# Bounding the number of indirect gathers that the Pool queue keeps outstanding for the embedding rows of slots 1 to 7

A Trainium2 kernel in raw Bass, reviewed for correctness before it was run.

## The reference

~~~python
import numpy as np
import jax
import jax.numpy as jnp
def _softmax(x, axis=-1):
    return jax.nn.softmax(x, axis=axis)
def _gelu(x):
    return jax.nn.gelu(x, approximate=True)
def _silu(x):
    return jax.nn.silu(x)
def _sigmoid(x):
    return jax.nn.sigmoid(x)
def _layernorm(x, axis=-1, eps=1e-05):
    m = jnp.mean(x, axis=axis, keepdims=True)
    v = jnp.var(x, axis=axis, keepdims=True)
    return (x - m) / jnp.sqrt(v + eps)
def _scatter_add(tgt, idx, src, axis=0):
    return tgt.at[idx].add(src)
def _segment_sum(src, seg, n):
    return jax.ops.segment_sum(src, seg, n)
kernel_name = 'mk_dlrm_tower_d1_rec_r8_a2825f'
def setup_inputs(seed: int=0):
    np.random.seed(seed)
    _w = jnp.asarray
    def _rec_inputs():
        import jax
        import jax.numpy as jnp
        _tk = jax.random.key(seed)
        dense_ctx = jax.random.normal(jax.random.fold_in(_tk, 190), (512, 16), jnp.float32)
        ids = jnp.stack([jax.random.randint(jax.random.fold_in(_tk, 200 + f), (512,), 0, v, jnp.int32) for f, v in enumerate([1250, 1250, 1250, 1250, 1000, 12500, 1250, 1000])], axis=1)
        tbl_0 = 0.05 * jax.random.normal(jax.random.fold_in(_tk, 500 + 0), (1250, 1024), jnp.float32)
        tbl_1 = 0.05 * jax.random.normal(jax.random.fold_in(_tk, 500 + 1), (1250, 1024), jnp.float32)
        tbl_2 = 0.05 * jax.random.normal(jax.random.fold_in(_tk, 500 + 2), (1250, 1024), jnp.float32)
        tbl_3 = 0.05 * jax.random.normal(jax.random.fold_in(_tk, 500 + 3), (1250, 1024), jnp.float32)
        tbl_4 = 0.05 * jax.random.normal(jax.random.fold_in(_tk, 500 + 4), (1000, 1024), jnp.float32)
        tbl_5 = 0.05 * jax.random.normal(jax.random.fold_in(_tk, 500 + 5), (12500, 1024), jnp.float32)
        tbl_6 = 0.05 * jax.random.normal(jax.random.fold_in(_tk, 500 + 6), (1250, 1024), jnp.float32)
        tbl_7 = 0.05 * jax.random.normal(jax.random.fold_in(_tk, 500 + 7), (1000, 1024), jnp.float32)
        _rk = jax.random.fold_in(_tk, 7)
        W_top1 = 0.0310087 * jax.random.normal(jax.random.fold_in(_tk, 801), (1040, 512), jnp.float32)
        W_top2 = 0.0441942 * jax.random.normal(jax.random.fold_in(_tk, 802), (512, 256), jnp.float32)
        W_top3 = 0.0625 * jax.random.normal(jax.random.fold_in(_tk, 803), (256, 1), jnp.float32)
        b_top1 = jnp.zeros((512,), jnp.float32)
        b_top2 = jnp.zeros((256,), jnp.float32)
        return (dense_ctx, ids, tbl_0, tbl_1, tbl_2, tbl_3, tbl_4, tbl_5, tbl_6, tbl_7, W_top1, b_top1, W_top2, b_top2, W_top3)
    dense_ctx, ids, tbl_0, tbl_1, tbl_2, tbl_3, tbl_4, tbl_5, tbl_6, tbl_7, W_top1, b_top1, W_top2, b_top2, W_top3 = _rec_inputs()
    def _L0_rec_setup():
        import jax, jax.numpy as jnp
        import numpy as np
        B, F, H = (1024, 8, 1024)
        def _linear_params(key, fan_in, fan_out):
            kw, kb = jax.random.split(key)
            w = jax.random.normal(kw, (fan_in, fan_out), dtype=jnp.float32) * 0.02
            b = jax.random.normal(kb, (fan_out,), dtype=jnp.float32) * 0.02
            return (w, b)
        key = jax.random.key(seed)
        ks = jax.random.split(key, 7)
        field_vectors = jax.random.normal(ks[0], (B, F, H), dtype=jnp.float32)
        Wn1, bn1 = _linear_params(ks[1], H, H)
        Wn2, bn2 = _linear_params(ks[2], H, H)
        Wa1, ba1 = _linear_params(ks[3], 2 * H, H)
        Wa2, ba2 = _linear_params(ks[4], H, H)
        Wo1, bo1 = _linear_params(ks[5], 2 * H, H)
        Wo2, bo2 = _linear_params(ks[6], H, H)
        not_idx = jnp.array([2, 3], dtype=jnp.int64)
        and_pairs = jnp.array([[0, 1], [2, 3]], dtype=jnp.int64)
        or_pairs = jnp.array([[4, 5]], dtype=jnp.int64)
        return {'field_vectors': field_vectors, 'Wn1': Wn1, 'bn1': bn1, 'Wn2': Wn2, 'bn2': bn2, 'Wa1': Wa1, 'ba1': ba1, 'Wa2': Wa2, 'ba2': ba2, 'Wo1': Wo1, 'bo1': bo1, 'Wo2': Wo2, 'bo2': bo2, 'not_idx': not_idx, 'and_pairs': and_pairs, 'or_pairs': or_pairs}
    _L0_rec_all = _L0_rec_setup()
    _L0_rec_in = {k: v for k, v in _L0_rec_all.items() if k in ('Wn1', 'bn1', 'Wn2', 'bn2', 'Wa1', 'ba1', 'Wa2', 'ba2', 'Wo1', 'bo1', 'Wo2', 'bo2', 'not_idx', 'and_pairs', 'or_pairs')}
    del _L0_rec_all
    return {'dense_ctx': dense_ctx, 'ids': ids, 'tbl_0': tbl_0, 'tbl_1': tbl_1, 'tbl_2': tbl_2, 'tbl_3': tbl_3, 'tbl_4': tbl_4, 'tbl_5': tbl_5, 'tbl_6': tbl_6, 'tbl_7': tbl_7, 'W_top1': W_top1, 'b_top1': b_top1, 'W_top2': W_top2, 'b_top2': b_top2, 'W_top3': W_top3, 'L0_rec_Wn1': _L0_rec_in['Wn1'], 'L0_rec_bn1': _L0_rec_in['bn1'], 'L0_rec_Wn2': _L0_rec_in['Wn2'], 'L0_rec_bn2': _L0_rec_in['bn2'], 'L0_rec_Wa1': _L0_rec_in['Wa1'], 'L0_rec_ba1': _L0_rec_in['ba1'], 'L0_rec_Wa2': _L0_rec_in['Wa2'], 'L0_rec_ba2': _L0_rec_in['ba2'], 'L0_rec_Wo1': _L0_rec_in['Wo1'], 'L0_rec_bo1': _L0_rec_in['bo1'], 'L0_rec_Wo2': _L0_rec_in['Wo2'], 'L0_rec_bo2': _L0_rec_in['bo2'], 'L0_rec_not_idx': _L0_rec_in['not_idx'], 'L0_rec_and_pairs': _L0_rec_in['and_pairs'], 'L0_rec_or_pairs': _L0_rec_in['or_pairs']}
def reference(dense_ctx, ids, tbl_0, tbl_1, tbl_2, tbl_3, tbl_4, tbl_5, tbl_6, tbl_7, W_top1, b_top1, W_top2, b_top2, W_top3, L0_rec_Wn1, L0_rec_bn1, L0_rec_Wn2, L0_rec_bn2, L0_rec_Wa1, L0_rec_ba1, L0_rec_Wa2, L0_rec_ba2, L0_rec_Wo1, L0_rec_bo1, L0_rec_Wo2, L0_rec_bo2, L0_rec_not_idx, L0_rec_and_pairs, L0_rec_or_pairs):
    import jax
    import jax.numpy as jnp
    def _L0_rec_ref(field_vectors, Wn1, bn1, Wn2, bn2, Wa1, ba1, Wa2, ba2, Wo1, bo1, Wo2, bo2, not_idx, and_pairs, or_pairs):
        import jax, jax.numpy as jnp
        import numpy as np
        B, F, H = (1024, 8, 1024)
        def _linear_params(key, fan_in, fan_out):
            kw, kb = jax.random.split(key)
            w = jax.random.normal(kw, (fan_in, fan_out), dtype=jnp.float32) * 0.02
            b = jax.random.normal(kb, (fan_out,), dtype=jnp.float32) * 0.02
            return (w, b)
        num_fields = field_vectors.shape[1]
        x_not = jnp.take(field_vectors, not_idx, axis=1)
        t = jnp.tanh(jax.nn.relu(x_not @ Wn1 + bn1) @ Wn2 + bn2)
        iv = field_vectors.at[:, not_idx, :].set(t)
        def pair_fuse(pairs, W1, b1, W2, b2):
            v = jnp.concatenate([jnp.take(iv, pairs[:, 0], axis=1), jnp.take(iv, pairs[:, 1], axis=1)], axis=-1)
            return jax.nn.relu(v @ W1 + b1) @ W2 + b2
        and_out = pair_fuse(and_pairs, Wa1, ba1, Wa2, ba2)
        or_out = pair_fuse(or_pairs, Wo1, bo1, Wo2, bo2)
        processed = jnp.zeros((num_fields,), dtype=field_vectors.dtype).at[and_pairs.reshape(-1)].set(1.0).at[or_pairs.reshape(-1)].set(1.0)
        remaining = 1.0 - processed
        sum_res = and_out.sum(axis=1) + or_out.sum(axis=1) + jnp.einsum('bfh,f->bh', iv, remaining)
        count = and_pairs.shape[0] + or_pairs.shape[0] + remaining.sum()
        return sum_res / count
    e = jnp.stack([tbl_0[ids[:, 0]], tbl_1[ids[:, 1]], tbl_2[ids[:, 2]], tbl_3[ids[:, 3]], tbl_4[ids[:, 4]], tbl_5[ids[:, 5]], tbl_6[ids[:, 6]], tbl_7[ids[:, 7]]], axis=1)
    z = _L0_rec_ref(e, L0_rec_Wn1, L0_rec_bn1, L0_rec_Wn2, L0_rec_bn2, L0_rec_Wa1, L0_rec_ba1, L0_rec_Wa2, L0_rec_ba2, L0_rec_Wo1, L0_rec_bo1, L0_rec_Wo2, L0_rec_bo2, L0_rec_not_idx, L0_rec_and_pairs, L0_rec_or_pairs)
    z = z.reshape(z.shape[0], -1)
    h = jnp.concatenate([z, dense_ctx], axis=1)
    h = jnp.maximum(h @ W_top1 + b_top1, 0.0)
    h = jnp.maximum(h @ W_top2 + b_top2, 0.0)
    y = h @ W_top3
    return y
_drawn_inputs = setup_inputs
def setup_inputs(seed=0):
    import zlib
    import numpy as np
    out = dict(_drawn_inputs(seed))
    spreads = {'b_top1': (0.0, 0.1), 'b_top2': (0.0, 0.1)}
    factors = {'tbl_0': 4.332,
     'tbl_1': 4.528,
     'tbl_2': 8.0,
     'tbl_3': 8.0,
     'tbl_4': 4.766,
     'tbl_5': 4.729,
     'L0_rec_Wn1': 8.0,
     'L0_rec_bn1': 8.0,
     'L0_rec_Wn2': 8.0,
     'L0_rec_bn2': 8.0,
     'L0_rec_Wa1': 2.948,
     'L0_rec_ba1': 3.815,
     'L0_rec_Wo1': 3.554,
     'L0_rec_bo1': 7.943,
     'L0_rec_Wo2': 2.855}
    for name, (base, spread) in spreads.items():
        noise = np.random.default_rng([zlib.crc32(name.encode()), seed]).standard_normal(out[name].shape)
        drawn = base * np.exp(spread * noise) if base else spread * noise
        out[name] = jnp.asarray(drawn.astype(out[name].dtype))
    for name, factor in factors.items():
        out[name] = (out[name] * factor).astype(out[name].dtype)
    return out
~~~

## The kernel before

This version passed the check below.

Parts that the change does not touch are left out, as marked.

~~~python
from contextlib import ExitStack
import concourse.bass as bass
from concourse import mybir
FP32 = mybir.dt.float32
FP32R = mybir.dt.float32r
INT32 = mybir.dt.int32
ALU = mybir.AluOpType
ACT = mybir.ActivationFunctionType
AX = mybir.AxisListType
P = 128
B = 512
F = 8
H = 1024
KT = H // P
Q = 4
QC = H // Q
GROUPS = B // 32
BT = B // P
D1, D2, DENSE = 512, 256, 16
DG = 32
TOP1_PIECES = D1 // P
SLOTS = 8
PAIR_SLOTS = SLOTS - 2
SLOT_BUF = [0, 1, 4, 5, 6, 7, 6, 7]
T0_BUF, T1_BUF = 0, 1
ROW_BUF, SETUP_BUF = 2, 7
V_BUF, Z_BUF, TOP_BUF, LAST_BUF = 4, 5, 6, 7
BN1, BN2, BA1, BO1, BA2, BO2, BT1, BT2, W3 = 0, 8, 16, 24, 32, 40, 48, 52, 54
COLS = 56
C_ROW4, C_ROW, C_FIELD, C_BUF = 0, 8, 16, 24
CONSTS = 32
I_TILE, I_PICK, I_GROUP = 0, BT * F, BT * F + SLOTS
INTS = I_GROUP + GROUPS * F
P1, P2, Q5, Q6, Q7, P4, Q3 = range(7)
ORDER = [(P1, P2, Q5, Q6, Q7, P4, Q3), (P1, P2, Q5, Q3, Q6, Q7, P4), (P1, P2, Q5, Q6, Q7, P4, Q3)]
BANK_A, BANK_B = 4, 0
IDLE_PRODUCTS, IDLE_BETWEEN = 36, 4
def bank_of(m):
    return (m + 4) % 8
STAGE_ENTRY = [0, 7, 14]
STAGE_HALVES = [1, 1, 2]
OZ, Z, TOP = 28, 32, 40
ENTRIES = 42
QUARTERS_OF = [4] * OZ + [8] * (Z - OZ) + [4] * (ENTRIES - Z)
Z_PARTS = [(6, 0, 0), (6, 1, 0), (7, 0, 0), (7, 1, 0), (7, 1, 1), (7, 0, 1), (6, 1, 1), (6, 0, 1)]
KEPT_X = (Z + 4, Z + 5)
def x_slot(e):
    return 4 * (e % 2) if e < Z + 4 else 4 * ((e + 1) % 2)
FIRST = [sum(QUARTERS_OF[:e]) for e in range(ENTRIES + 1)]
QUARTERS = FIRST[ENTRIES]
PIECES = QUARTERS // 2 + 1
DENSE_K = 8 * KT + TOP1_PIECES
def half_batch(i):
    return slice(256 * i, 256 * i + 256)
def stage_of(e):
    return 0 if e < 7 else 1 if e < 14 else 2
def product_of(e):
    s = stage_of(e)
    return ORDER[s][(e - STAGE_ENTRY[s]) // STAGE_HALVES[s]]
def half_of(e):
    s = stage_of(e)
    return (e - STAGE_ENTRY[s]) % STAGE_HALVES[s]
def last_half(e):
    return half_of(e) == STAGE_HALVES[stage_of(e)] - 1
def entry_of(s, j, half=0):
    return STAGE_ENTRY[s] + ORDER[s].index(j) * STAGE_HALVES[s] + half
def matrix_of(e):
    return stage_of(e) + half_of(e)
LOADED = {P1: (0, 0), P2: (1, 0), Q7: (0, 1), Q3: (1, 1)}
ADDED = {Q5: (0, 1), Q6: (1, 1), Q7: (1, 1), P4: (1, 0)}
R_SLOT = 4
R_PIECES = [2 * e + h for s in range(3) for j in ORDER[s] if j in (P2, Q7, Q3) for half in range(STAGE_HALVES[s])
            for e in [entry_of(s, j, half)] for h in range(2)]
def raw_slot(n):
    if n >= 2 * OZ:
        return (n - 2 * OZ) % 7
    if n in R_PIECES:
        return R_SLOT + R_PIECES.index(n) % 3
    s, half = stage_of(n // 2), half_of(n // 2)
    if s == 0 and product_of(n // 2) in (Q6, P4):
        return 2 + n % 2
    return 2 * (half if s == 2 else s) + n % 2
RAW_LOADED, W_SUMMED = {}, {}
_loads, _sums = [0, 0, 16, 16, 0, 0, 0], [0] * 7
for _n in range(PIECES):
    _j, _slot = product_of(_n // 2) if _n < 2 * OZ else None, raw_slot(_n)
    if _j is None or _j in LOADED:
        _loads[_slot] += 16
    RAW_LOADED[_n] = _loads[_slot]
    if _j in ADDED and _n // 2 != entry_of(0, Q5):
        _sums[_slot] += 16
        W_SUMMED[_n] = _sums[_slot]
def x_done(e, kk):
    return x0_done(1, 2 * e + kk) if e < 2 else 8 + 2 * (e - 2 - sum(e >= i for i in KEPT_X)) + kk + 1
def x0_done(h, pair):
    return 4 * h + pair + 1
KEPT = [{P1: "C11", P2: "C22", Q6: "C12", Q7: "C22"}, {P1: "C11", Q5: "C22", Q6: "C12"},
        {P1: "C11", Q6: "C12", Q7: "C22"}]
COMBINED = [{P2: ("C11", 9, 10), Q7: ("C22", 2, 3), Q3: ("C12", 1, 1)},
            {P2: ("C11", 2, 3), Q6: ("C12", 2, 3), Q7: ("C22", 1, 2)},
            {P2: ("C11", 2, 3), Q7: ("C22", 2, 3), Q3: ("C12", 1, 1)}]
S1, S3, S2, S4 = range(4)
def kept_count(s, j, m):
    return 4 * (sum(len(KEPT[i]) for i in range(s)) + list(KEPT[s]).index(j)) + m + 1
def ev_count(s, which, m):
    return 12 * s + 4 * [c for c, _, _ in COMBINED[s].values()].index(which) + m + 1
def combined_in(t, step):
    found = []
    for e in range(OZ):
        if last_half(e):
            s, j = stage_of(e), product_of(e)
            for m in range(4):
                if j in COMBINED[s] and FIRST[e] + m + COMBINED[s][j][1 + step] == t:
                    found.append((s, j, m))
    return found
SUMS_AT = {
    (0, S1, 0): (4, 5), (0, S2, 0): (7, 8), (0, S3, 0): (11, 12), (0, S4, 0): (15, 17),
    (1, S1, 0): (28, 29), (1, S3, 0): (30, 31), (1, S2, 0): (32, 33), (1, S4, 0): (34, 36),
    (2, S1, 0): (65, 67), (2, S1, 1): (68, 71), (2, S3, 0): (72, 74), (2, S2, 0): (75, 76),
    (2, S3, 1): (76, 77), (2, S2, 1): (79, 80), (2, S4, 0): (81, 82), (2, S4, 1): (83, 84),
}
SUMS = sorted((t, key, i) for key, at in SUMS_AT.items() for i, t in enumerate(at))
SUM_COUNT = {(*key, i): n + 1 for n, (t, key, i) in enumerate(SUMS)}
SPLIT_AT = {1: (2, 3), 2: (2, 3), 13: (2, 3), TOP: (0, 1)}
TURNS_AT = {1: (3, 4), 2: (19, 21, 23, 24), 3: (27, 31, 35, 39), 4: (40, 41, 43, 44),
            5: (55, 56, 59, 60), 6: (95, 99, 103, 107), 7: (111, 112, 117, 119)}
REGS_AT = {45: (2, 3), 47: (4, 5), 51: (6, 7)}
def sum_done(s, which, half, kk):
    return max(SUM_COUNT[s, which, half, i] for i in range(2)) if s == 0 else SUM_COUNT[s, which, half, kk]
def dlrm_tower(nc, table, ints, weights, cols, consts, identity, dense_t, w_dense, out, zero_row):
    table_quarters = table.rearrange("v (q c) -> (v q) c", q=Q)
    with ExitStack() as ctx:
        def sb(name, shape, dt):
            return ctx.enter_context(nc.sbuf_tensor(name, shape, dt))
        def sem(name):
            return ctx.enter_context(nc.semaphore(name))
        XR = sb("XR", [P, 8, KT, B], FP32)
        XO = sb("XO", [P, 8, 2, B], FP32R)
        WO = sb("WO", [P, 2, 2, 1024], FP32R)
        WR = sb("WR", [P, 7, 1024], FP32)
        ident = sb("ident", [P, P], FP32R)
        col = sb("col", [P, COLS], FP32)
        rows0 = sb("rows0", [P, 2, BT], INT32)
        rows = sb("rows", [P, SLOTS - 1, GROUPS], INT32)
        rows_rest = sb("rows_rest", [P, BT, F], INT32)
        tab = sb("tab", [P, 8], INT32)
        inv = sb("inv", [P, 1], FP32)
        wti = sb("wti", [P, 2], FP32)
        final_bias = sb("final_bias", [P, KT], FP32)
        PS = ctx.enter_context(nc.psum_tensor("PS", [P, KT, B], FP32))
        idle = XO[:, KT - 1, 1, 256:]
        XO_f = XO[:, :, :, :].rearrange("p k s b -> p k s b")
        WO_t = WO[:, :, :, :].rearrange("p r s (m k c) -> p r s m k c", m=2, k=4)
        def flat(buf):
            return XR[:, buf, :, :].rearrange("p k b -> p (k b)")
        setup_f = flat(SETUP_BUF)
        at = [0]
        def scratch(n):
            at[0] += n
            return setup_f[:, at[0] - n:at[0]]
        int_in = scratch(INTS).bitcast(INT32)
        cst = scratch(CONSTS)
        ident_in = scratch(P)
        row4 = scratch(GROUPS * F)
        row_t = scratch(BT * F)
        prod_t = scratch(2 * BT * F)
        rows_f = scratch((SLOTS - 1) * GROUPS)
        rows0_f = scratch(2 * BT)
        hot = scratch(SLOTS * F)
        in_pair, rest, is_not, wx, tmp8 = (scratch(F) for _ in range(5))
        both = scratch(2 * PAIR_SLOTS * F)
        sel = scratch(2 * PAIR_SLOTS)
        buf_f = scratch(PAIR_SLOTS)
        buf_d = scratch(PAIR_SLOTS)
        wt_prod = scratch(2 * F)
        wt = scratch(2)
        same = scratch(1)
        cnt = scratch(1)
        prods = scratch((SLOTS - 1) * GROUPS * F)
        def rest_tile(b):
            k = 2 * (b % 2)
            return XR[:, V_BUF + b // 2, k:k + 2, :].rearrange("p k b -> p (k b)")
        Lf = flat(LAST_BUF)
        dense_raw = Lf[0:3 * DG, 0:B + D1]
        dense_x, dense_w = XO[0:3 * DG, KT - 1, 0, :], XO[0:3 * DG, KT - 1, 1, :]
        h2 = [Lf[:, 2 * B + B * k:3 * B + B * k] for k in range(D2 // P)]
        y_sb = Lf[0:1, 4 * B:5 * B]
        ints_in, consts_in, ident_in_done, cols_in, dense_in, out_done = (
            sem(n) for n in ("ints_in", "consts_in", "ident_in", "cols_in", "dense_in", "out_done"))
        chain = sem("chain")
        idle_ready, rows0_ready, rows1_ready, rows2_ready, ident_ready, setup_done = (
            sem(n) for n in ("idle_ready", "rows0_ready", "rows1_ready", "rows2_ready", "ident_ready", "setup_done"))
        x0_in = [sem(f"x0_in{b}") for b in range(BT)]
        x0_turned, x0_raw = sem("x0_turned"), sem("x0_raw")
        x1_in = [sem(f"x1_in{b}") for b in range(2)]
        x1_turned, x1_raw = sem("x1_turned"), sem("x1_raw")
        raw_in = [sem(f"raw_in{r}") for r in range(7)]
        w_sum = [sem(f"w_sum{r}") for r in range(7)]
        w_hi, w_lo = sem("w_hi"), sem("w_lo")
        x_hi, x_lo = sem("x_hi"), sem("x_lo")
        quarter = sem("quarter")
        field_in = {(s, h): sem(f"field_in{s}_{h}") for s in range(2, SLOTS) for h in range(2)}
        field1_in = [sem(f"field1_in{i}") for i in range(2)]
        turned = sem("turned")
        t1_sum, t1_copy, sums = sem("t1_sum"), sem("t1_copy"), sem("sums")
        kept, dve_ev, pair_sums = sem("kept"), sem("dve_ev"), sem("pair_sums")
        c_out = {c: sem(f"{c}_out") for c in ("C11", "C12", "C21", "C22")}
        or_out, zr_ready, z_out = sem("or_out"), sem("zr_ready"), sem("z_out")
        rest_in = [sem(f"rest_in{b}") for b in range(BT)]
        z_part, rest_turned, rest_added = sem("z_part"), sem("rest_turned"), sem("rest_added")
        dense_zero, dense_hi, dense_lo = sem("dense_zero"), sem("dense_hi"), sem("dense_lo")
        top1_out, top_hi, top_lo = sem("top1_out"), sem("top_hi"), sem("top_lo")
        top2_done, h2_ready, y_done, y_ready = (sem(n) for n in ("top2_done", "h2_ready", "y_done", "y_ready"))
        def turned_count(slot, h):
            return 2 if slot == 1 else 4 * (slot - 2) + 2 * h + 4
        def staging(slot, h):
            if (slot, h) == (6, 0):
                return flat(3)[:, 0:8 * QC]
            if slot in (6, 7):
                return flat({(6, 1): 4, (7, 0): 5, (7, 1): 4}[slot, h])[:, 8 * QC:16 * QC]
            if slot == 5:
                return flat(2 + h)[:, 0:8 * QC]
            return flat({1: 4, 2: 5, 3: 6, 4: 7}[slot])[:, 8 * QC * h:8 * QC * (h + 1)]
        def z_place(k):
            return (k + 4) % 8
        def source(e, kk, regs):
            k = 2 * kk
            if e < OZ:
                s, j, half = stage_of(e), product_of(e), half_of(e)
                if s == 2 and j in (P1, P2, P4):
                    slot = (2 if j in (P1, P2) else 4) + half
                    k0 = k + (4 if j == P1 else 0)
                    return XR[:, bass.ds(regs[slot], 1), k0:k0 + 2, :].rearrange("p o k b -> p (o k) b")
                buf, k0 = operand_place(s, j, half)
                return XR[:, buf, k0 + k:k0 + k + 2, :]
            if e < Z:
                slot, k0 = 6 + (e - OZ) // 2, 4 * (e % 2) + k
                return XR[:, bass.ds(regs[slot], 1), k0:k0 + 2, :].rearrange("p o k b -> p (o k) b")
            if e < TOP:
                matrix, kh, _ = Z_PARTS[e - Z]
                return XR[:, matrix - 4, 4 * kh + k:4 * kh + k + 2, :]
            k0 = z_place(4 * (e - TOP) + k)
            return XR[:, Z_BUF, k0:k0 + 2, :]
        def operand_place(s, j, half):
            if s == 2:
                return {Q5: (2 + half, 4), Q6: (4 + half, 4), Q7: (6 + half, 4), Q3: (4 + half, 0)}[j]
            one, two, s1, s2 = ((0, 1, (2, 4), (3, 0)) if s == 0 else (2, 3, (1, 0), (2, 0)))
            return {P1: (one, 0), P2: (one, 4), Q5: s1, Q6: s2, Q7: (two, 0), P4: (two, 4), Q3: (one, 4)}[j]
        def out_place(s, which):
            one, two = ((2, 3), (0, 1), (2, 3))[s]
            return {"C11": (one, 0), "C12": (one, 4), "C21": (two, 0), "C22": (two, 4)}[which]
        def place(s, which, m):
            buf, k = out_place(s, which)
            return XR[:, buf, k + m, :]
        BIAS = [BN1, BN2, BA1]
        FUNC = [ACT.Relu, ACT.Tanh, ACT.Relu]
        def bias_of(s, which, m):
            c = BIAS[s] + (4 if which in ("C12", "C22") else 0) + m
            return col[:, c:c + 1]
        def x0_bank(pair):
            return PS[:, pair, :].rearrange("p (k b) -> p k b", k=2)
        def pair_regs(eng, slots):
            return {s: eng.value_load(tab[0:1, s - 2:s - 1], min_val=0, max_val=7) for s in slots}
        def k_half(e, kh):
            return 1 - kh if stage_of(e) == 2 else kh
        def block_rows(n):
            e, h = n // 2, n % 2
            if e < OZ:
                kh, mh = LOADED[product_of(e)]
                return 8 * matrix_of(e) + 4 * mh + 2 * h, k_half(e, kh)
            if 2 * n < FIRST[Z]:
                i = n - 2 * OZ
                return 8 * (4 + i // 8) + 2 * (i % 4), i // 4 % 2
            i = n - FIRST[Z] // 2
            if 2 * n < FIRST[TOP]:
                matrix, kh, mh = Z_PARTS[i // 2]
                return 8 * matrix + 4 * mh + 2 * (i % 2), kh
            return 8 * KT + 2 * (i % 2), i // 2 - len(Z_PARTS)
        def quadrant_rows(block, kh):
            return weights[block:block + 2, :, 512 * kh:512 * (kh + 1)].rearrange("m p c -> p m c")
        def raw_piece(slot):
            return WR[:, slot, :].rearrange("p (m c) -> p m c", m=2)
        block = ctx.enter_context(nc.Block())
        @block.sync
        def _(sp):
            sp.dma_start(int_in, ints).then_inc(ints_in, 16)
            def load(n):
                slot = raw_slot(n)
                sp.dma_start(raw_piece(slot), quadrant_rows(*block_rows(n))).then_inc(raw_in[slot], 16)
            def load_after(n, split):
                sp.wait_ge(w_lo, split + 1)
                load(n)
            load(0)
            load(1)
            for b in range(2):
                sp.wait_ge(x0_in[b], 16)
            for h in range(2):
                sp.dma_start(raw_piece(2 + h), quadrant_rows(4 + 2 * h, 0)).then_inc(raw_in[2 + h], 16)
                for b in range(2 * h, 2 * h + 2):
                    sp.wait_ge(x0_in[b], 16)
            load(2)
            load(3)
            load(8)
            for n, split in ((9, 2), (12, 3), (13, 8), (16, 9), (14, 10), (15, 11), (17, 12), (20, 13), (28, 14),
                             (29, 15), (21, 16), (24, 17), (25, 20), (32, 21),
                             (33, 24), (34, 25), (30, 26), (31, 27), (35, 32), (44, 33),
                             (45, 34), (46, 35), (47, 44), (52, 45), (53, 46), (54, 47), (56, 48), (57, 49), (58, 50),
                             (59, 51), (55, 52), (60, 53), (61, 54), (62, 55)):
                load_after(n, split)
            for n in range(63, PIECES - 1):
                load_after(n, n - 7)
            sp.wait_ge(x_lo, x_done(Z - 1, 1))
            sp.wait_ge(dense_zero, 1)
            for i in range(3):
                sp.dma_start(dense_raw[DG * i:DG * i + DENSE, 0:B], dense_t).then_inc(dense_in, 16)
                sp.dma_start(dense_raw[DG * i:DG * i + DENSE, B:], w_dense).then_inc(dense_in, 16)
            last = PIECES - 1
            sp.wait_ge(w_lo, last - 6)
            sp.dma_start(WR[:, raw_slot(last), :],
                         weights[DENSE_K:DENSE_K + 1, :, :].rearrange("o p c -> p (o c)"))\
                .then_inc(raw_in[raw_slot(last)], 16)
            sp.wait_ge(y_ready, 1)
            sp.dma_start(out.rearrange("b o -> o b"), y_sb).then_inc(out_done, 16)
            sp.wait_ge(out_done, 16)
        @block.gpsimd
        def _(pool):
            pool.wait_ge(rows0_ready, 1)
            for b in range(BT):
                pool.indirect_dma_start(flat(ROW_BUF)[:, H * b:H * (b + 1)], None, table,
                                        bass.IndirectOffsetOnAxis(ap=rows0[:, 0, b:b + 1], axis=0))\
                    .then_inc(x0_in[b], 16)
            for b in range(2):
                pool.indirect_dma_start(staging(1, 0)[:, H * b:H * (b + 1)], None, table,
                                        bass.IndirectOffsetOnAxis(ap=rows0[:, 1, b:b + 1], axis=0))\
                    .then_inc(x1_in[b], 16)
            def gather_half(slot, h, groups=range(8)):
                to = staging(slot, h)
                for g in groups:
                    pool.indirect_dma_start(
                        to[:, QC * g:QC * (g + 1)], None, table_quarters,
                        bass.IndirectOffsetOnAxis(ap=rows[:, slot - 1, 8 * h + g:8 * h + g + 1], axis=0),
                    ).then_inc(field_in[slot, h], 16)
            def gather_quarter(i):
                for g in range(4 * i, 4 * i + 4):
                    pool.indirect_dma_start(
                        staging(1, 1)[:, QC * g:QC * (g + 1)], None, table_quarters,
                        bass.IndirectOffsetOnAxis(ap=rows[:, 0, 8 + g:9 + g], axis=0)).then_inc(field1_in[i], 16)
            def add_quadrant(n, split):
                e, h, slot = n // 2, n % 2, raw_slot(n)
                kh, mh = ADDED[product_of(e)]
                kh = k_half(e, kh)
                if n // 2 == entry_of(0, Q6):
                    pool.wait_ge(t1_copy, h + 1)
                elif split is None:
                    pool.wait_ge(raw_in[slot], RAW_LOADED[n])
                else:
                    pool.wait_ge(w_lo, split + 1)
                pool.dma_start(raw_piece(slot), quadrant_rows(8 * matrix_of(e) + 4 * mh + 2 * h, kh),
                               accum_op=ALU.add).then_inc(w_sum[slot], 16)
            def add_piece(s, j, h, half=0):
                e = entry_of(s, j, half)
                before = None if j == Q7 else entry_of(s, {Q5: P1, Q6: Q5, P4: Q6}[j], half)
                add_quadrant(2 * e + h, None if before is None else 2 * before + h)
            pool.wait_ge(rows1_ready, 1)
            for i in range(2):
                gather_quarter(i)
            for h in range(2):
                add_piece(0, Q6, h)
            pool.wait_ge(rows2_ready, 1)
            gather_half(2, 0)
            for h in range(2):
                add_piece(0, Q7, h)
            gather_half(2, 1, range(4))
            for h in range(2):
                add_piece(0, P4, h)
            gather_half(2, 1, range(4, 8))
            gather_half(3, 0)
            gather_half(3, 1)
            pool.wait_ge(setup_done, 1)
            gather_half(4, 0)
            for h in range(2):
                add_piece(1, Q5, h)
            gather_half(4, 1)
            add_piece(1, Q7, 0)
            for h in range(2):
                add_piece(1, Q6, h)
            add_piece(1, Q7, 1)
            for h in range(2):
                add_piece(1, P4, h)
            pool.wait_ge(sums, sum_done(1, S4, 0, 1))
            pool.wait_ge(x_lo, x_done(entry_of(1, Q7), 1))
            for h in range(2):
                gather_half(5, h)
            for half in range(2):
                for h in range(2):
                    add_piece(2, Q5, h, half)
            pool.wait_ge(turned, turned_count(5, 1))
            gather_half(6, 0)
            for j in (Q6, Q7, P4):
                for half in range(2):
                    for h in range(2):
                        add_piece(2, j, h, half)
            pool.wait_ge(x_lo, x_done(entry_of(2, Q6, 0), 1))
            pool.wait_ge(sums, sum_done(2, S4, 0, 1))
            gather_half(6, 1)
            pool.wait_ge(x_lo, x_done(entry_of(2, Q6, 1), 1))
            pool.wait_ge(sums, sum_done(2, S4, 1, 1))
            gather_half(7, 0)
            pool.wait_ge(turned, turned_count(6, 1))
            gather_half(7, 1)
            pool.wait_ge(x_lo, x_done(entry_of(2, Q3, 1), 1))
            for f in range(F):
                for b in range(BT):
                    if f:
                        pool.wait_ge(rest_in[b], 16 * f)
                    pool.indirect_dma_start(
                        rest_tile(b), None, table,
                        bass.IndirectOffsetOnAxis(ap=rows_rest[:, b, f:f + 1], axis=0),
                        compute_op=ALU.add if f else ALU.bypass,
                        bounds_check=zero_row - 1 if f else None, oob_is_err=not f,
                    ).then_inc(rest_in[b], 16)
        @block.scalar
        def _(act):
            act.dma_start(cst, consts).then_inc(consts_in, 16)
            act.dma_start(ident_in, identity).then_inc(ident_in_done, 16)
            act.dma_start(col[:, :], cols).then_inc(cols_in, 16)
            def split_w(n):
                slot = raw_slot(n)
                if n // 2 == entry_of(0, Q5):
                    act.wait_ge(t1_sum, n % 2 + 1)
                elif n in W_SUMMED:
                    act.wait_ge(w_sum[slot], W_SUMMED[n])
                else:
                    act.wait_ge(raw_in[slot], RAW_LOADED[n])
                if n >= 2:
                    act.wait_ge(quarter, 2 * n - 2)
                nc.scalar.activation(WO[:, n % 2, 0, :], WR[:, slot, :], ACT.Copy).then_inc(w_hi, 1)
            def split_x(e, kk):
                if e in KEPT_X:
                    return
                act.wait_ge(quarter, FIRST[e - 1])
                s1 = x_slot(e) + 2 * kk
                scale = 1.0
                if e < OZ:
                    s, j, half = stage_of(e), product_of(e), half_of(e)
                    if j in (Q5, Q6, Q7, Q3):
                        act.wait_ge(sums, sum_done(s, {Q5: S1, Q6: S2, Q7: S3, Q3: S4}[j], half, kk))
                    elif s == 0:
                        act.wait_ge(x1_raw, x0_done(0, 3))
                        act.wait_ge(turned, turned_count(1, 1))
                    elif s == 1:
                        act.wait_ge(c_out[{P1: "C11", P2: "C12", P4: "C22"}[j]], 2 * kk + 2)
                    else:
                        for c in ("C12", "C22") if j == P1 else ("C11", "C21"):
                            act.wait_ge(c_out[c], 8)
                        act.wait_ge(turned, turned_count((4 if j == P4 else 2) + half, 1))
                    if j in (Q6, Q7):
                        scale = -1.0
                elif e < Z:
                    act.wait_ge(turned, turned_count(6 + (e - OZ) // 2, 1))
                elif e < TOP:
                    matrix, kh, _ = Z_PARTS[e - Z]
                    act.wait_ge(pair_sums if matrix == 6 else or_out, 4 * kh + 2 * kk + 2)
                else:
                    act.wait_ge(rest_added if e == TOP else z_out, 2 * kk + 2)
                nc.scalar.activation(XO[:, s1:s1 + 2, 0, :], source(e, kk, regs), ACT.Copy, scale=scale)\
                    .then_inc(x_hi, 1)
            def activate(s, which, m):
                act.wait_ge(dve_ev, ev_count(s, which, m))
                nc.scalar.activation(place(s, which, m), place(s, which, m), FUNC[s],
                                     bias=bias_of(s, which, m)).then_inc(c_out[which], 1)
            def activate_later(t):
                for s, j, m in combined_in(t, 1):
                    activate(s, COMBINED[s][j][0], m)
            def evacuate(t):
                e = max(i for i in range(ENTRIES) if FIRST[i] <= t)
                m = t - FIRST[e]
                if e < OZ:
                    s, j = stage_of(e), product_of(e)
                    if not last_half(e):
                        return
                    if j in KEPT[s]:
                        act.wait_ge(quarter, t + 1)
                        if e == 0:
                            act.wait_ge(x0_turned, x0_done(1, 3))
                        elif s == 2 and j == P1:
                            act.wait_ge(turned, turned_count(5, 0))
                        bank = (BANK_B if j in (P2, Q5) else BANK_A) + m
                        nc.scalar.activation(place(s, KEPT[s][j], m), PS[:, bank, :], ACT.Copy).then_inc(kept, 1)
                    elif j == P4:
                        act.wait_ge(quarter, t + 1)
                        if s == 0:
                            act.wait_ge(sums, sum_done(0, S4, 0, 0))
                        if s == 2:
                            act.wait_ge(turned, turned_count(6, 0))
                        nc.scalar.activation(place(s, "C21", m), PS[:, BANK_A + m, :], FUNC[s],
                                             bias=bias_of(s, "C21", m)).then_inc(c_out["C21"], 1)
                elif e == Z - 1:
                    act.wait_ge(quarter, t + 1)
                    if m == 0:
                        act.wait_ge(pair_sums, KT)
                    nc.scalar.activation(XR[:, 3, m, :], PS[:, bank_of(m), :], ACT.Relu,
                                         bias=col[:, BO1 + m:BO1 + m + 1])\
                        .then_inc(or_out, 1)
                elif e == TOP + 1:
                    act.wait_ge(quarter, t + 1)
                    nc.scalar.activation(XR[:, TOP_BUF, m, :], PS[:, bank_of(m), :], ACT.Relu,
                                         bias=col[:, BT1 + m:BT1 + m + 1])\
                        .then_inc(top1_out, 1)
                    act.wait_ge(top1_out, m + 1)
                    nc.scalar.activation(XO[:, 4 + m, 0, :], XR[:, TOP_BUF, m, :], ACT.Copy).then_inc(top_hi, 1)
            split_w(0)
            split_w(1)
            def x0_hi(h, pair):
                act.wait_ge(x0_turned, x0_done(h, pair))
                nc.scalar.activation(XO[:, 2 * pair:2 * pair + 2, 0, half_batch(h)], x0_bank(pair), ACT.Copy)\
                    .then_inc(x_hi, 1)
            def x0_keep(h, pair):
                act.wait_ge(x_lo, x0_done(h, pair))
                nc.scalar.activation(XR[:, 0, 2 * pair:2 * pair + 2, half_batch(h)], x0_bank(pair), ACT.Copy)\
                    .then_inc(x0_raw, 1)
            x0_hi(0, 0)
            x0_hi(0, 1)
            x0_keep(0, 0)
            x0_keep(0, 1)
            x0_hi(0, 2)
            x0_hi(0, 3)
            x0_hi(1, 0)
            x0_hi(1, 1)
            x0_keep(0, 2)
            x0_keep(0, 3)
            x0_keep(1, 0)
            x0_keep(1, 1)
            x0_hi(1, 2)
            x0_hi(1, 3)
            x0_keep(1, 2)
            x0_keep(1, 3)
            act.wait_ge(cols_in, 16)
            regs = {}
            for e in range(ENTRIES):
                n_q = QUARTERS_OF[e]
                split_at = SPLIT_AT.get(e, (1, 2))
                for m in range(n_q):
                    t = FIRST[e] + m
                    if t == FIRST[TOP + 1]:
# ... lines 546 to 577 left out
        def _(dve):
# ... lines 579 to 583 left out
            V_ = nc.vector
# ... lines 585 to 686 left out
            def turn(slot, i):
                if slot == 1:
                    dve.wait_ge(field1_in[i], 16 * 4)
                    i += 2
                else:
                    dve.wait_ge(field_in[slot, i // 2], 16 * 8)
                h, b = i // 2, 128 * i
                if i == 0 and slot == 2:
# ... lines 695 to 1023 left out
def kernel(**inputs):
# ... lines 1025 to 1049 left out
    arrays = {
        "table": np.concatenate([*tables, np.zeros((1, H), np.float32)]),
        "ints": np.concatenate([by_tile, np.broadcast_to(picks, (P, SLOTS)), np.tile(by_group, (Q, 1))], axis=1),
# ... lines 1053 to 1061 left out
    for name, x in arrays.items():
        arrays[name] = x = np.ascontiguousarray(x)
        args.append(nc.dram_tensor(name, x.shape, mybir.dt.from_np(x.dtype), kind="ExternalInput").ap())
    out = nc.dram_tensor("out", (B, 1), FP32, kind="ExternalOutput").ap()
# ... lines 1066 to 1069 left out
~~~

## The change

The Pool queue issues eight indirect gathers per half field, or four per quarter of slot 1, and previously issued them back to back. The change introduces `IN_FLIGHT = 2` and makes Pool wait on the gathers' own completion semaphore before each further gather, so that about two are outstanding at a time. This should leave room on the shared DMA engines for weight loads and accumulating weight DMAs. Destinations, indices and consumers' final counts stay as they were.

~~~diff
--- before.py
+++ after.py
@@ -49,8 +49,9 @@
 FIRST = [sum(QUARTERS_OF[:e]) for e in range(ENTRIES + 1)]
 QUARTERS = FIRST[ENTRIES]
 PIECES = QUARTERS // 2 + 1
 DENSE_K = 8 * KT + TOP1_PIECES
+IN_FLIGHT = 2
 def half_batch(i):
     return slice(256 * i, 256 * i + 256)
 def stage_of(e):
     return 0 if e < 7 else 1 if e < 14 else 2
@@ -335,14 +336,18 @@
                     .then_inc(x1_in[b], 16)
             def gather_half(slot, h, groups=range(8)):
                 to = staging(slot, h)
                 for g in groups:
+                    if g >= IN_FLIGHT:
+                        pool.wait_ge(field_in[slot, h], 16 * (g - IN_FLIGHT + 1))
                     pool.indirect_dma_start(
                         to[:, QC * g:QC * (g + 1)], None, table_quarters,
                         bass.IndirectOffsetOnAxis(ap=rows[:, slot - 1, 8 * h + g:8 * h + g + 1], axis=0),
                     ).then_inc(field_in[slot, h], 16)
             def gather_quarter(i):
                 for g in range(4 * i, 4 * i + 4):
+                    if g % 4 >= IN_FLIGHT:
+                        pool.wait_ge(field1_in[i], 16 * (g % 4 - IN_FLIGHT + 1))
                     pool.indirect_dma_start(
                         staging(1, 1)[:, QC * g:QC * (g + 1)], None, table_quarters,
                         bass.IndirectOffsetOnAxis(ap=rows[:, 0, 8 + g:9 + g], axis=0)).then_inc(field1_in[i], 16)
             def add_quadrant(n, split):
~~~

## The check

The check is the build for the chip, then a run in the instruction-level simulator with its race detector on. The run must end, and the outputs must be finite and agree with the reference within bounds. The ways it can end:

A. it passes
B. a data race: two accesses to the same memory (SBUF, PSUM or DRAM) that nothing orders, a PSUM bank conflict among them
C. a semaphore race: a wait that different increments can meet, or an increment or clear that is not ordered with a wait and can change what the wait sees
D. deadlock or hang: instructions wait on each other for ever, whether the build finds the cycle, the simulator stops, or the run times out
E. NaN or inf turns up in an output or on the way
F. wrong values: finite, but they differ from the reference by more than the check allows
G. a read of memory that was never written or still holds another tile's data, or an access out of bounds
H. the build refuses the kernel: no space, an operand or instruction that the hardware rules do not allow, or a check of the builder such as low-precision accumulation
I. the chip stops the program with an error

## The review, before the run

**Increments against the new waits.** This is the riskiest area. In `gather_half`, every gather ends in `.then_inc(field_in[slot, h], 16)`, and gather g now first runs `pool.wait_ge(field_in[slot, h], 16 * (g - IN_FLIGHT + 1))`.

- At g=2 the wait is for 16, with gathers 0 and 1 issued. The semaphore can reach 32.
- At g=3 the wait is for 32, with 0, 1 and 2 issued. It can reach 48.
- At g=7 the wait is for 96, with seven issued. It can reach 112.

Every wait therefore asks for one gather fewer than have been issued, and nothing orders those gathers among themselves. At g=2 the 16 may come from gather 0, from gather 1, or from a mix of their per-engine increments. The Trainium skill's DMA page says that sharing a queue does not order completions, and that two in-flight DMAs on one semaphore can fill each other's count.

`gather_quarter` has the same shape. `field1_in[i]` is waited for at 16 with two gathers issued and at 32 with three issued. The first such wait executed is in `gather_quarter(0)`, just after `rows1_ready`.

**How the old code used these semaphores.** It waited only where the count covered every increment issued so far.

- `turn` waits `field_in[slot, i // 2], 16 * 8` and `field1_in[i], 16 * 4`, which are all of them.
- `x0_in[b]` and `x1_in[b]` are one semaphore per gather.
- `rest_in[b]` takes `16 * f` only after exactly f gathers, each issued behind a wait for the previous one.
- `field1_in` is already two semaphores, where one with waits at 64 and 128 would otherwise have served.

The new waits are the first in the shown code to take part of a set of concurrent increments.

**Does data depend on it?** No. The gathers write disjoint slices `to[:, QC * g:QC * (g + 1)]`, and their only consumers in view wait for the full count. An early pass of the throttle lets a different pair, or more than two, be outstanding but exposes no unfinished bytes. A data race or wrong values from this are unlikely. The objection is to the semaphore itself, and a detector that checks waits need not find a data hazard.

**Deadlock.** Each new wait is at most 16 × (gathers already issued − 1), so the gathers in front of it can always satisfy it. The split call `gather_half(2, 1, range(4))` followed by `range(4, 8)` keeps absolute g. At g=4 the wait is 48 with four issued, so it is reachable. Pool waits on nothing but its own DMAs here, so no new cross-engine cycle appears. Later `add_piece` calls are delayed, but their order is unchanged.

**Staging buffers.** The waits before reuse are unchanged: `setup_done` before `gather_half(4, h)`, and `turned`, `sums` and `x_lo` before `gather_half(5, h)`, `(6, 0)`, `(6, 1)`, `(7, 0)` and `(7, 1)`. Issuing later within a call cannot weaken them.

**Index rows.** `rows` is still read behind `rows1_ready`, `rows2_ready` and `setup_done`. Offsets `8 * h + g` and `8 + g` are unchanged, so there are no new uninitialised or out-of-bounds reads.

**Build and numerics.** No tensor, semaphore, operand shape, dtype or arithmetic changes. `IN_FLIGHT` is a module constant defined before use.

**Least trusted place.** It is `pool.wait_ge(field1_in[i], 16 * (g % 4 - IN_FLIGHT + 1))` and its twin in `gather_half`. A window of one would be determinate, because the wait would cover everything issued. A sliding window of two needs a semaphore per in-flight slot. The one way to pass is a checker that treats gathers from one queue as finishing in order, or that ignores waits no data relies on. The existing split of semaphores argues against the first.

Chances: A 16%, B 2%, C 78%, D 2%, E 0%, F 1%, G 0%, H 1%, I 0%.

Forecast: C

## The result

The version failed with a semaphore race.

~~~text
SemaphoreRace: Pool (I-235) waits for semaphore $154 field1_in0 >= 16, which can be met by Pool (I-229) (incremented it to 16) and also by Pool (I-232) (incremented it to 32): on hardware the wait may pass after either.
~~~

## The repair

A later version passed the same check. Against the failing version:

~~~diff
--- before.py
+++ after.py
@@ -44,19 +44,18 @@
 QUARTERS_OF = [4] * OZ + [8] * (Z - OZ) + [4] * (ENTRIES - Z)
 Z_PARTS = [(6, 0, 0), (6, 1, 0), (7, 0, 0), (7, 1, 0), (7, 1, 1), (7, 0, 1), (6, 1, 1), (6, 0, 1)]
 KEPT_X = (Z + 4, Z + 5)
 def x_slot(e):
     return 4 * (e % 2) if e < Z + 4 else 4 * ((e + 1) % 2)
 FIRST = [sum(QUARTERS_OF[:e]) for e in range(ENTRIES + 1)]
 QUARTERS = FIRST[ENTRIES]
 PIECES = QUARTERS // 2 + 1
 DENSE_K = 8 * KT + TOP1_PIECES
-IN_FLIGHT = 2
 def half_batch(i):
     return slice(256 * i, 256 * i + 256)
 def stage_of(e):
     return 0 if e < 7 else 1 if e < 14 else 2
 def product_of(e):
     s = stage_of(e)
     return ORDER[s][(e - STAGE_ENTRY[s]) // STAGE_HALVES[s]]
 def half_of(e):
     s = stage_of(e)
@@ -331,28 +330,24 @@
                                         bass.IndirectOffsetOnAxis(ap=rows0[:, 0, b:b + 1], axis=0))\
                     .then_inc(x0_in[b], 16)
             for b in range(2):
                 pool.indirect_dma_start(staging(1, 0)[:, H * b:H * (b + 1)], None, table,
                                         bass.IndirectOffsetOnAxis(ap=rows0[:, 1, b:b + 1], axis=0))\
                     .then_inc(x1_in[b], 16)
             def gather_half(slot, h, groups=range(8)):
                 to = staging(slot, h)
                 for g in groups:
-                    if g >= IN_FLIGHT:
-                        pool.wait_ge(field_in[slot, h], 16 * (g - IN_FLIGHT + 1))
                     pool.indirect_dma_start(
                         to[:, QC * g:QC * (g + 1)], None, table_quarters,
                         bass.IndirectOffsetOnAxis(ap=rows[:, slot - 1, 8 * h + g:8 * h + g + 1], axis=0),
                     ).then_inc(field_in[slot, h], 16)
             def gather_quarter(i):
                 for g in range(4 * i, 4 * i + 4):
-                    if g % 4 >= IN_FLIGHT:
-                        pool.wait_ge(field1_in[i], 16 * (g % 4 - IN_FLIGHT + 1))
                     pool.indirect_dma_start(
                         staging(1, 1)[:, QC * g:QC * (g + 1)], None, table_quarters,
                         bass.IndirectOffsetOnAxis(ap=rows[:, 0, 8 + g:9 + g], axis=0)).then_inc(field1_in[i], 16)
             def add_quadrant(n, split):
                 e, h, slot = n // 2, n % 2, raw_slot(n)
                 kh, mh = ADDED[product_of(e)]
                 kh = k_half(e, kh)
                 if n // 2 == entry_of(0, Q6):
                     pool.wait_ge(t1_copy, h + 1)
@@ -362,18 +357,20 @@
                     pool.wait_ge(w_lo, split + 1)
                 pool.dma_start(raw_piece(slot), quadrant_rows(8 * matrix_of(e) + 4 * mh + 2 * h, kh),
                                accum_op=ALU.add).then_inc(w_sum[slot], 16)
             def add_piece(s, j, h, half=0):
                 e = entry_of(s, j, half)
                 before = None if j == Q7 else entry_of(s, {Q5: P1, Q6: Q5, P4: Q6}[j], half)
                 add_quadrant(2 * e + h, None if before is None else 2 * before + h)
             pool.wait_ge(rows1_ready, 1)
             for i in range(2):
+                for ready, count in ((x1_in[0], 16), (x1_in[1], 16)) if i == 0 else ((field1_in[0], 16 * 4),):
+                    pool.wait_ge(ready, count)
                 gather_quarter(i)
             for h in range(2):
                 add_piece(0, Q6, h)
             pool.wait_ge(rows2_ready, 1)
             gather_half(2, 0)
             for h in range(2):
                 add_piece(0, Q7, h)
             gather_half(2, 1, range(4))
             for h in range(2):
~~~

## Which parts matter

Each of these was run through the same check:

- only the part of the repair at lines 340 to 341 (from `if g >= IN_FLIGHT:`) of the failing version: failed with a semaphore race, as before
- only the part of the repair at lines 348 to 349 (from `if g % 4 >= IN_FLIGHT:`) of the failing version: failed with a semaphore race ("SemaphoreRace: Pool (I-264) waits for semaphore $142 field_in2_0 >= 16, which can be met by Pool (I-258) (incremented it to 16) and also by Pool (I-261) (incremented it to 32): on hardware the wait may pass after either.")
- only the part of the repair at lines 371 to 371 (from `gather_quarter(i)`) of the failing version: failed with a semaphore race, as before
- the repair without its part at lines 53 to 53 (from `IN_FLIGHT = 2`) of the failing version: passed the check
- the repair without its part at lines 371 to 371 (from `gather_quarter(i)`) of the failing version: passed the check

## Why

**The fault.** Two added waits ask for part of what concurrent DMAs add to one semaphore. They are `pool.wait_ge(field1_in[i], 16 * (g % 4 - IN_FLIGHT + 1))` in `gather_quarter` and `pool.wait_ge(field_in[slot, h], 16 * (g - IN_FLIGHT + 1))` in `gather_half`. Each gather adds 16 to the semaphore on completion. With `IN_FLIGHT = 2`, gather g waits for 16 × (g − 1) after g gathers have been issued, which can bring the semaphore to 16 × g.

**How the message arises.**
- In `gather_quarter(0)`, g=0 and g=1 are issued without a wait on `field1_in[0]`.
- At g=2 Pool waits for 16 × (2 − 2 + 1) = 16. This is Pool's only wait for 16 on that semaphore, since g=3 waits for 32.
- Only the gathers of g=0 and g=1 have been issued by then, so they are the two increments the tool names: I-229 to 16 and I-232 to 32. I-235 belongs to the wait at g=2.
- Nothing orders the two gathers, so either one may finish first. The wait does not say which one it saw, and the detector stops there.

`gather_half` has the same arithmetic. With only the `gather_quarter` waits removed, the run failed at `field_in2_0 >= 16`, which is slot 2, half 0, g=2, again with two candidate increments.

**What removes it.** Two parts of the repair matter, and each is needed:
- Removing only the `gather_half` wait (lines 340 to 341) failed as before on `field1_in0`.
- Removing only the `gather_quarter` wait (lines 348 to 349) moved the failure to `field_in2_0`.
- The repair without its part at line 371 passed, so removing both waits is enough, apart from the deleted constant.

This is a cure. In the code shown, no partial count of these semaphores is waited for any longer. The waits shown for these semaphores take everything issued on them: `dve.wait_ge(field1_in[i], 16 * 4)` and `dve.wait_ge(field_in[slot, i // 2], 16 * 8)`. The gathers are still unordered among themselves, but nothing depends on their order, because they write disjoint slices.

**What has nothing to do with it.**
- Deleting `IN_FLIGHT = 2` is tidying. The repair passed with the constant kept.
- The part added at 371 puts waits in front of the quarters: both `x1_in` semaphores at 16 before the first, and `field1_in[0]` at `16 * 4` before the second. Alone it left the failure as it was, and the repair passes without it. It is a coarser throttle that the checker accepts, since each count covers all of that semaphore's gathers.

**What the evidence does not settle.** The two removals with neither other part were not run as such, though an unused constant cannot change the program. No run shows whether a fine throttle would pass. A window of one, waiting for `16 * g` before gather g, has the form of the existing `pool.wait_ge(rest_in[b], 16 * f)`, which was in the version that passed. A window of two with one semaphore per in-flight slot is the other natural form. Both are not run. The runs show no timings, so neither the value nor the cost of any throttle is known.

## On a chip

Probably no wrong data: the gathers write disjoint slices and the waits in `turn` take the full count, so an early pass only changes which gathers are still outstanding. The page "DMA: Bandwidth & Descriptors" of the Trainium skill says that a DMA's 16 is made of separate engine increments and that two DMAs in flight on one semaphore can fill each other's count, so on a chip 16 need not mean that either gather has landed. This rests on that page and on the code; no run on a chip is shown.

## The review in hindsight

The review forecast the right letter and named the wait that failed first. The deciding step was to compare each wait with the increments already issued, not just with whether it could be met: "At g=2 the wait is for 16, with gathers 0 and 1 issued. The semaphore can reach 32." Closing the deadlock question would not have exposed this, because the waits are all reachable.

The second deciding step was to keep data apart from semaphores. The review found that the slices are disjoint and the consumers wait for the full count, and still did not conclude a pass: "The objection is to the semaphore itself". It also used the surrounding code as evidence, noting that `field1_in` was already split in two and that `rest_in[b]` takes `16 * f` only behind the previous wait.

Both sites were named, which the part runs confirm as separately sufficient to fail. Its remark that a window of one would be determinate, and a sliding window of two needs a semaphore per slot, remains not run.

## What to carry to other kernels

When a change throttles DMAs by waiting on their own completion semaphore, compare each wait with every increment that can have been issued on its semaphore by then. If the wait asks for fewer and nothing orders those DMAs, different increments can meet it, and the race detector refuses it even where no data depends on it. The waits shown on the gathers' semaphores in the versions that passed took everything issued on the semaphore so far. Search for the same arithmetic in sibling helpers, since removing the site that was reported first here only moved the report to the other.
